# A change to a kernel

A Trainium2 kernel in raw Bass. Each change is traced through the code before it is run; then its result is given, and at the end why.

## The inputs

The reference program's inputs, by name, type and shape:

~~~text
x: float32 [12500, 256]
src: int32 [212500]
dst: int32 [212500]
L0_gnn_W: float32 [8, 256, 32]
L0_gnn_a_src: float32 [8, 32, 1]
L0_gnn_a_dst: float32 [8, 32, 1]
L0_ffn_Wr: float32 [256, 8]
L0_ffn_br: float32 [8]
L0_ffn_W1: float32 [8, 256, 256]
L0_ffn_b1: float32 [8, 256]
L0_ffn_g1: float32 [8, 256]
L0_ffn_be1: float32 [8, 256]
L0_ffn_m1: float32 [8, 256]
L0_ffn_v1: float32 [8, 256]
L0_ffn_W2: float32 [8, 256, 256]
L0_ffn_b2: float32 [8, 256]
L0_ffn_g2: float32 [8, 256]
L0_ffn_be2: float32 [8, 256]
L0_ffn_m2: float32 [8, 256]
L0_ffn_v2: float32 [8, 256]
L0_ffn_Wo: float32 [8, 256, 256]
L0_ffn_bo: float32 [8, 256]
L1_gnn_weight: float32 [512, 256]
L1_gnn_bias: float32 [256]
L1_ffn_gate_w: float32 [256, 8]
L1_ffn_gate_b: float32 [8]
L1_ffn_w1: float32 [8, 256, 1024]
L1_ffn_b1: float32 [8, 1024]
L1_ffn_w2: float32 [8, 1024, 256]
L1_ffn_b2: float32 [8, 256]
~~~

## The kernel

This version passes the check below. Parts that the changes do not touch are left out, as marked.

~~~python
import math
from contextlib import ExitStack
import concourse.bass as bass
from concourse import mybir
FP32 = mybir.dt.float32
BF16 = mybir.dt.bfloat16
F32R = mybir.dt.float32r
I32 = mybir.dt.int32
U32 = mybir.dt.uint32
ALU = mybir.AluOpType
ACT = mybir.ActivationFunctionType
AX = mybir.AxisListType
ADD, SUB, MUL, MAX, MIN = ALU.add, ALU.subtract, ALU.mult, ALU.max, ALU.min
REDUCE_MAX = bass.bass_isa.ReduceOp.max
P = 128
N = 12500
D = 256
KB = D // P
# ... lines 19 to 24 left out
NT = -(-N // P)
# ... lines 26 to 34 left out
EROWS = RB * P + PADR
# ... lines 36 to 42 left out
WT = 18
THIRDS = 6
TT = WT // THIRDS
WIN0 = 2 * VT
OVER0 = 3 * VT
QUARTERS = (5, 4, 5, 4)
STARTS = (0, 5, 9, 14)
OT = 2
# ... lines 51 to 56 left out
TC = 256
# ... lines 58 to 67 left out
def build(nc, a, out, scratch):
    top = ExitStack()
    with top:
        def sem(ctx, name, pool_dma=False):
            if pool_dma:
                return top.enter_context(nc.semaphore(name))
            one = ctx.enter_context(nc.semaphore(name))
# ... lines 75 to 86 left out
        def sbuf(ctx, name, shape, dt=FP32):
            return ctx.enter_context(nc.sbuf_tensor(name, shape, dt))
        def psum(ctx, name, shape=(P, 512), dt=FP32):
# ... lines 90 to 123 left out
def prepare(nc, a, k, scratch, ctx, sem, sbuf, psum):
# ... lines 125 to 155 left out
    with nc.Block() as block:
        @block.gpsimd
        def _(gp):
# ... lines 159 to 162 left out
            gp.iota(iota_i[:, :], [[1, RB * P]], base=0, channel_multiplier=0).then_inc(consts, 1)
            gp.iota(node0_i[:, :], [[P - 1, 2]], base=0, channel_multiplier=P).then_inc(consts, 1)
            gp.memset(k["ident"][:, :], 0.0).then_inc(consts, 1)
            gp.wait_ge(consts, 3)
            gp.affine_select(out=k["ident"][:, :], in_=k["ident"][:, :], compare_op=ALU.not_equal, fill=1.0,
                             base=0, pattern=[[-1, P]], channel_multiplier=1).then_inc(consts, 1)
# ... lines 169 to 176 left out
        def _(sp):
# ... lines 178 to 188 left out
            for name in ("dst", "src"):
                to = scratch[name + "_p"]
                sp.dma_start(to[0:full].rearrange("(b r c) -> r b c", r=P, c=P), raw[name][:, :, :]).then_inc(listed, 16)
                sp.dma_start(to[full:EROWS * P].rearrange("(r c) -> r c", c=P), pad[name][:, :]).then_inc(listed, 16)
# ... lines 193 to 197 left out
            for i, to in enumerate((lows, highs)):
                sp.dma_start(to[:, :], ends_d[i:i + 1, :].to_broadcast([P, RB * P])).then_inc(spread, 16)
            sp.wait_ge(listed, 64)
        @block.vector
        def _(v):
# ... lines 203 to 214 left out
            step(nc.vector.tensor_copy(k["iota"][:, :], iota_i[:, 0:P]))
# ... lines 216 to 232 left out
            step(nc.vector.scalar_tensor_tensor(in2[:, 0, :], k["iota"][:, :], -float(P), in1[:, 0, :], ADD, MUL))
            step(nc.vector.scalar_tensor_tensor(in2[:, 1, :], k["iota"][:, :], 1.0, in1[:, 1, :], ADD, MUL))
# ... lines 235 to 237 left out
            nc.vector.scalar_tensor_tensor(span[:, :], tiles[:, :], float(P), span[:, :], MUL, ADD).then_inc(span_ok, 1)
# ... lines 239 to 252 left out
def project_attention(nc, a, k, scratch, ctx, sem, sbuf, psum):
# ... lines 254 to 271 left out
    const = sem(ctx, "a_const")
# ... lines 273 to 287 left out
    passed = sem(ctx, "a_passed")
# ... lines 289 to 292 left out
        for par in range(2):
# ... lines 294 to 296 left out
    with nc.Block() as block:
# ... lines 298 to 343 left out
        def _(gp):
            gp.memset(mhalf[:, :], -0.5).then_inc(const, 1)
            gp.wait_ge(const, 1)
# ... lines 347 to 383 left out
        def _(s):
# ... lines 385 to 387 left out
            def body(g, i, par, last):
                s.wait_ge(h_out[par], i * 16 + 16)
                for j in range(GT + 1):
                    if j < GT:
# ... lines 392 to 394 left out
                        nc.scalar.copy(xT[b][:, :], ps_t[b][:, 0:D]).then_inc(xT_ok, 1)
# ... lines 396 to 404 left out
                s.dma_start(rows(scratch["tab_s"], g), k["sd"][:, bass.ds(g * GT, GT), 0:H]).then_inc(s_out, 16)
# ... lines 406 to 412 left out
def hold(eng, passed):
    eng.sem_inc(passed, 1)
def node_numbers(nc, k, v, node_no, nodes_ok, passed):
    for par in range(2):
        nc.vector.tensor_scalar(node_no[par][:, :], k["iota"][:, :], float((par - 2) * P), None, ADD).then_inc(nodes_ok, 1)
    def start(n, par):
        v.wait_ge(nodes_ok, n + 1)
        nc.vector.tensor_scalar(node_no[par][:, :], node_no[par][:, :], float(2 * P), None, ADD).then_inc(nodes_ok, 1)
        v.wait_ge(nodes_ok, n + 3)
# ... lines 422 to 425 left out
class Split:
# ... lines 427 to 432 left out
    def at(self, *index):
# ... lines 434 to 442 left out
        self.n, self.half, self.par = n, half, par
# ... lines 444 to 447 left out
def bounds(nc, a, k, scratch, ctx, sem, sbuf, psum):
# ... lines 449 to 466 left out
    ones = sbuf(ctx, "b_ones", [P, P])
# ... lines 468 to 478 left out
    dstb = sbuf(ctx, "b_dst", [P, WT * P], I32)
    ST = sbuf(ctx, "b_ST", [P, 2, TT, P])
# ... lines 481 to 496 left out
    const, exps_in, q_ok, pp_ok, pp_out, blank_ok, blanked = map(s_, (
# ... lines 498 to 502 left out
    staged, ST_ok, z_ps, z_dv, z_done, dv, passed = map(s_, ("staged", "ST_ok", "z_ps", "z_dv", "z_done", "dv", "passed"))
# ... lines 504 to 511 left out
    def scans(eng, name, window):
# ... lines 513 to 522 left out
        def rest():
            eng.wait_ge(list_ok, 1)
            count = eng.value_load(blist[0:1, P:P + 1], min_val=1, max_val=NT)
            with eng.Fori(0, count) as it:
                tile(eng.value_load(blist[0:1, bass.ds(it, 1)], min_val=0, max_val=NT - 1))
        return first, rest
    with nc.Block() as block:
        @block.sync
        def _(sp):
# ... lines 532 to 539 left out
            def window(r, n, w):
                sp.wait_ge(z_done, r * THIRDS + THIRDS)
                hold(sp, passed)
                e0 = sp.value_load(k["visits"][0:1, bass.ds(n, 1)], min_val=0, max_val=ET * P)
# ... lines 544 to 546 left out
                at = sp.snap(edge, min_val=0, max_val=EROWS * P - WT * P)
                sp.dma_start(src[:, :], scratch["src_p"][bass.ds(at, WT * P)].rearrange("(p c) -> p c", c=WT)).then_inc(staged, 16)
                sp.dma_start(dstb[:, :], scratch["dst_p"][bass.ds(at, WT * P)].rearrange("(x c) -> x c", x=1)
                             .to_broadcast([P, WT * P])).then_inc(staged, 16)
# ... lines 551 to 567 left out
        def _(gp):
            gp.memset(mhalf[:, :], -0.5).then_inc(const, 1)
            gp.memset(ones[:, :], 1.0).then_inc(const, 1)
            gp.memset(tri[:, :], 1.0).then_inc(const, 1)
            gp.iota(node_i[:, :], [[P, NT]], base=0, channel_multiplier=1).then_inc(const, 1)
            gp.wait_ge(const, 4)
            gp.affine_select(out=tri[:, :], in_=tri[:, :], compare_op=ALU.is_gt, fill=0.0,
                             base=0, pattern=[[1, P]], channel_multiplier=-1).then_inc(const, 1)
# ... lines 576 to 580 left out
            def window(r, n, w):
                gp.wait_ge(staged, r * 32 + 32)
# ... lines 583 to 594 left out
        def _(v):
# ... lines 596 to 605 left out
            v.wait_ge(const, 5)
# ... lines 607 to 612 left out
            step(nc.vector.tensor_scalar(tail[:, :], k["iota"][0:1, :], -float(NT), None, ADD))
            step(nc.vector.scalar_tensor_tensor(cand[:, 0:NT], row[:, 0:NT], one[1][:, :], tail[:, 0:NT], ALU.is_equal, MUL))
            step(nc.vector.tensor_reduce(na[:, :], cand[:, 0:NT], AX.X, MIN))
            step(nc.vector.tensor_scalar(na[:, :], na[:, :], float(NT), None, ADD))
# ... lines 617 to 623 left out
            nc.vector.memset(far[:, :], float(FAR)).then_inc(blank_ok, 1)
# ... lines 625 to 629 left out
            def window(r, n, w):
                v.wait_ge(staged, r * 32 + 32)
                hold(v, passed)
                def build(t):
                    nc.vector.tensor_tensor(
                        ST[:, t % 2, :, :],
                        dstb[:, :].rearrange("q (p c) -> q c p", c=WT)[:, t * TT:(t + 1) * TT, :],
                        node[:, bass.ds(n, 1)].rearrange("p (x y) -> p x y", x=1).to_broadcast([P, TT, P]),
                        ALU.is_equal).then_inc(ST_ok, 1)
# ... lines 639 to 658 left out
            def highest(i, to):
                nc.vector.tensor_reduce(zm[:, i:i + 1], zrun[:, :, :].rearrange("p t h -> p (t h)"), AX.X, MAX).then_inc(zm_ok, 1)
                v.wait_ge(zm_T, i + 1)
                step(nc.vector.tensor_reduce(to[:, :], ps_u[0:1, i * P:(i + 1) * P], AX.X, MAX))
# ... lines 663 to 675 left out
            def make_list(i, to):
# ... lines 677 to 680 left out
                nc.vector.tensor_scalar(hot[0:NT, :], k["iota"][0:NT, :], cc[0:NT, 1:2], cc[0:NT, 0:1], ALU.is_equal, MUL)\
# ... lines 682 to 684 left out
                if i == 0:
                    step(nc.vector.tensor_scalar(tail[:, :], k["iota"][0:1, :], tot[:, 0:1], float(NT), ALU.is_ge, MUL))
                    step(nc.vector.tensor_tensor(to[:, 0:P], ps_l[0:1, 8:8 + P], tail[:, :], ADD))
                else:
                    step(nc.vector.tensor_copy(to[:, 0:P], ps_l[0:1, 8:8 + P]))
                nc.vector.tensor_scalar(to[:, P:P + 1], tot[:, 0:1], 1.0, None, MAX).then_inc(list_ok if i else dv, 1)
# ... lines 691 to 700 left out
            nc.vector.scalar_tensor_tensor(cand[:, 0:NT], k["iota"][0:1, 0:NT], na[:, :], cand[:, 0:NT], ALU.not_equal, MUL)\
# ... lines 702 to 714 left out
        def _(pe):
# ... lines 716 to 722 left out
            pe.wait_ge(const, 5)
            def make_list(i, of):
                if i:
                    pe.wait_ge(cand_ok, 1)
                nc.tensor.matmul(ps_l[0:NT, 0:1], of[0:1, 0:NT], ones[0:1, 0:1], start=True, stop=True).then_inc(col_ps, 1)
# ... lines 728 to 731 left out
                nc.tensor.matmul(ps_l[0:1, 8 + P:9 + P], cc[0:NT, 0:1], ones[0:NT, 0:1], start=True, stop=True).then_inc(list_ps, 1)
            def window(r, n, w):
                for t in range(THIRDS):
                    pe.wait_ge(ST_ok, r * THIRDS + (t + 1))
                    hold(pe, passed)
                    for j in range(TT):
                        last = nc.tensor.matmul(ps_z[t % 2][:, j * 16:j * 16 + H + 1], ST[:, t % 2, j, :],
                                                an[:, bass.ds(n, 1), :].rearrange("p x c -> p (x c)"), start=True, stop=True)
# ... lines 740 to 752 left out
            nc.tensor.matmul(ps_b[0][:, 0:1], ones[0:1, 0:P], m_z[0:1, 0:1], start=True, stop=True).then_inc(m_all, 1)
        @block.scalar
        def _(s):
# ... lines 756 to 763 left out
            nc.scalar.activation(pp[:, :, H:2 * H], pp[:, :, 0:H], ACT.Exp, scale=LEAK).then_inc(pp_ok, 1)
# ... lines 765 to 767 left out
            for n in range(len(stages)):
                s.wait_ge(W_stage[n % 2], 32 * (n // 2 + 1))
                nc.scalar.copy(stages[n][0].at(*stage_part(n))[0], staged_w(n)).then_inc(W_high, 1)
# ... lines 771 to 775 left out
def overflow(nc, k, scratch, ctx, sem, sbuf, psum):
    node_i = sbuf(ctx, "o_node_i", [P, 2, NT + 1], I32)
    node = sbuf(ctx, "o_node", [P, 2, NT + 1])
    node_no = sbuf(ctx, "o_nodes", [P, P])
    src = sbuf(ctx, "o_src", [P, OT], I32)
    dst = sbuf(ctx, "o_dst", [P, OT], I32)
    dstb = sbuf(ctx, "o_dstb", [P, OT * P], I32)
    rows_ = sbuf(ctx, "o_rows", [P, OT, TA])
    S = sbuf(ctx, "o_S", [P, OT, P])
    ST = sbuf(ctx, "o_ST", [P, OT, P])
# ... lines 786 to 792 left out
    const, nodes_ok, staged, S_ok, E_ok, f_ok, w_ok, V_ok = map(s_, (
        "const", "nodes_ok", "staged", "S_ok", "E_ok", "f_ok", "w_ok", "V_ok"))
    summed, acc_ok, U_ok, kept, passed, node_ok = map(s_, ("summed", "acc_ok", "U_ok", "kept", "passed", "node_ok"))
    fetched = sem(ctx, "o_fetched", pool_dma=True)
    def pieces(eng, name, before, piece, after):
# ... lines 798 to 800 left out
        with eng.Fori(0, count) as it:
            n = eng.value_load(k["listed"][0:1, bass.ds(it, 1)], min_val=0, max_val=NT)
            many = eng.value_load(k["visits"][0:1, bass.ds(n + OVER0, 1)], min_val=1, max_val=ET)
# ... lines 804 to 808 left out
    with nc.Block() as block:
        @block.sync
        def _(sp):
            edge = sp.alloc_register("o_sp_edge")
            def piece(r, n, w):
                sp.wait_ge(summed, r + 1)
                hold(sp, passed)
                e0 = sp.value_load(k["visits"][0:1, bass.ds(n, 1)], min_val=0, max_val=ET * P)
# ... lines 817 to 820 left out
                at = sp.snap(edge, min_val=0, max_val=EROWS * P - OT * P)
                for to, name in ((src, "src_p"), (dst, "dst_p")):
                    sp.dma_start(to[:, :], scratch[name][bass.ds(at, OT * P)].rearrange("(p c) -> p c", c=OT)).then_inc(staged, 16)
                sp.dma_start(dstb[:, :], scratch["dst_p"][bass.ds(at, OT * P)].rearrange("(x c) -> x c", x=1)
                             .to_broadcast([P, OT * P])).then_inc(staged, 16)
            def after(it, n):
                sp.wait_ge(U_ok, it + 2)
                hold(sp, passed)
                sp.dma_start(scratch["over"][bass.ds(n * P, P), :], U[:, :]).then_inc(kept, 16)
# ... lines 830 to 833 left out
        def _(gp):
            gp.iota(node_i[:, 0, :], [[P, NT + 1]], base=0, channel_multiplier=0).then_inc(const, 1)
            gp.iota(node_i[:, 1, :], [[P, NT + 1]], base=0, channel_multiplier=1).then_inc(const, 1)
            def piece(r, n, w):
                gp.wait_ge(staged, r * 48 + 48)
# ... lines 839 to 844 left out
        def _(v):
            v.wait_ge(const, 2)
            nc.vector.tensor_copy(node[:, :, :], node_i[:, :, :]).then_inc(node_ok, 1)
            v.wait_ge(node_ok, 1)
            def before(it, n):
                nc.vector.tensor_tensor(node_no[:, :], k["iota"][:, :],
                                        node[:, 0, bass.ds(n, 1)].to_broadcast([P, P]), ADD).then_inc(nodes_ok, 1)
                v.wait_ge(nodes_ok, it + 1)
                hold(v, passed)
            def piece(r, n, w):
                v.wait_ge(staged, r * 48 + 48)
                hold(v, passed)
                nc.vector.tensor_tensor(
                    S[:, :, :], node_no[:, :].rearrange("p (x n) -> p x n", x=1).to_broadcast([P, OT, P]),
                    dst[:, :].rearrange("p (t y) -> p t y", y=1).to_broadcast([P, OT, P]), ALU.is_equal).then_inc(S_ok, 1)
                nc.vector.tensor_tensor(
                    ST[:, :, :], dstb[:, :].rearrange("q (p c) -> q c p", c=OT),
                    node[:, 1, bass.ds(n, 1)].rearrange("p (x y) -> p x y", x=1).to_broadcast([P, OT, P]), ALU.is_equal).then_inc(S_ok, 1)
                v.wait_ge(E_ok, r + 1)
# ... lines 864 to 882 left out
        def _(pe):
# ... lines 884 to 889 left out
            def piece(r, n, w):
                pe.wait_ge(S_ok, r * 2 + 2)
                hold(pe, passed)
                for j in range(OT):
                    last = nc.tensor.matmul(ps_e[:, j * 16:j * 16 + 2 * H], ST[:, j, :],
                                            k["q"][:, bass.ds(n, 1), :].rearrange("p x c -> p (x c)"), start=True, stop=True)
                last.then_inc(E_ok, 1)
# ... lines 897 to 904 left out
class Slot:
    def __init__(self, q, i):
        tile, self.c = divmod(i, 4)
        self.n = q.n * GM + (2 * GM + tile)
        self.a = q.n * NX + (2 * NX + i)
        self.par, self.side = tile % 2, i % 2
        self.size, self.first = QUARTERS[self.c], STARTS[self.c]
        self.exists = not isinstance(q.n, int) or 0 <= self.a < 4 * NT
def at_least(eng, one, count):
    if not (isinstance(count, int) and count <= 0):
        eng.wait_ge(one, count)
def attend_mix(nc, a, k, scratch, ctx, sem, sbuf, psum):
# ... lines 917 to 921 left out
    pair = range(2)
    big = max(QUARTERS)
    mhalf = sbuf(ctx, "mhalf4", [P, GM])
    ring = sbuf(ctx, "m_ring", [P, WT, TA])
    S = sbuf(ctx, "m_S", [P, WT, P], F32R)
    src = sbuf(ctx, "m_src", [P, WT], I32)
    dst = sbuf(ctx, "m_dst", [P, WT], I32)
    dstb = [sbuf(ctx, f"m_dstb{i}", [P, QUARTERS[i] * P], I32) for i in pair]
    ST = [sbuf(ctx, f"m_ST{i}", [P, QUARTERS[i], P]) for i in pair]
    Vf = sbuf(ctx, "m_V_full", [P, big, NA])
# ... lines 932 to 939 stand in the diff
    OV = sbuf(ctx, "mOV", [P, GM, NA])
    XL = OV[:, :, 0:D]
    XL2 = sbuf(ctx, "mXM", [P, GM, D])
    XF = sbuf(ctx, "mXT_full", [P, KB, T2])
    hf1, hf2 = (sbuf(ctx, f"m{n}_full", [P, KB, T2]) for n in ("h1", "h2"))
    XT = [Split(sbuf, ctx, f"mXT{i}", [P, KB, T2]) for i in pair]
    acc = [sbuf(ctx, f"macc{i}", [P, GM, D]) for i in pair]
    lg = [sbuf(ctx, f"mlg{i}", [P, GM, NX]) for i in pair]
    lm = [sbuf(ctx, f"mlm{i}", [P, GM]) for i in pair]
    ls = [sbuf(ctx, f"mls{i}", [P, GM]) for i in pair]
# ... lines 950 to 962 left out
    const = s_("const")
    staged = [s_(f"staged{c}") for c in range(4)]
    gathered = [sem(ctx, f"m_gathered{c}", pool_dma=True) for c in range(4)]
    nodes_ok, S_ok, E_ok, f_ok, w_ok, V_ok, summed, U_ok = map(s_, (
        "nodes_ok", "S_ok", "E_ok", "f_ok", "w_ok", "V_ok", "summed", "U_ok"))
    g_in = [s_(f"g_in{i}") for i in pair]
    g_free, over_ok, den_ok, rec_ok, att_ok, x1_ok = map(s_, ("g_free", "over_ok", "den_ok", "rec_ok", "att_ok", "x1_ok"))
    st_ok, mv_ok, ve_ok, rs_ok, xl_ok = map(s_, ("st_ok", "mv_ok", "ve_ok", "rs_ok", "xl_ok"))
    T_ok, XT_ok, lg_ps, lg_ok, lm_ok, ls_in, le_ok, ls_ok, lr_ok, wg_ok = map(s_, (
        "T_ok", "XT_ok", "lg_ps", "lg_ok", "lm_ok", "ls_in", "le_ok", "ls_ok", "lr_ok", "wg_ok"))
    wT_ps, wT_ok, bo_ps, acc_ok = map(s_, ("wT_ps", "wT_ok", "bo_ps", "acc_ok"))
# ... lines 974 to 979 stand in the diff
        body(Group(0, 0, 0), False, True)
        with eng.Fori(0, (Q - 5) // 2) as i:
            body(Group(i * 2 + 1, i, 1), True, True)
            body(Group(i * 2 + 2, i + 1, 0), True, True)
        for n in range(Q - 4, Q):
            body(Group(n, n // 2, n % 2), True, n < Q - 1)
    starts = (Group(-2, -1, 0), Group(-1, -1, 1))
    g0 = Group(0, 0, 0)
    last = Group(Q - 1, (Q - 1) // 2, 0)
    def rows(dram, q):
        return dram[bass.ds(q.n * T2, T2), :].rearrange("(t p) f -> p t f", p=P)
    with nc.Block() as block:
        @block.sync
        def _(sp):
            def stage(s):
                if not s.exists:
# ... lines 996 to 1002 stand in the diff
                for to, name in ((src, "src_p"), (dst, "dst_p")):
                    sp.dma_start(to[:, s.first:s.first + s.size], scratch[name][edges].rearrange("(p c) -> p c", c=s.size))\
                        .then_inc(staged[s.c], 16)
                sp.dma_start(dstb[s.side][:, 0:s.size * P], scratch["dst_p"][edges].rearrange("(x c) -> x c", x=1)
                             .to_broadcast([P, s.size * P])).then_inc(staged[s.c], 16)
            def load(q):
                at_least(sp, g_free, q.n - 1)
                hold(sp, passed)
                at_least(sp, T_ok, q.n)
                hold(sp, passed)
# ... lines 1013 to 1019 left out
            def body(q, before, after):
                for e in range(NX):
                    stage(Slot(q, e + 4))
# ... lines 1023 to 1026 left out
                    if e == 6:
                        sp.dma_start(scratch["buf"][bass.ds(q.n * (FILL * P), FILL * P), :].rearrange("(t p) f -> p t f", p=P),
                                     scratch["empty"].rearrange("p (x f) -> p x f", x=1).to_broadcast([P, FILL, XW])).then_inc(filled, 16)
            for i in range(4):
                stage(Slot(starts[0], i))
            load(g0)
            for q in starts:
                for e in range(NX):
                    stage(Slot(q, e + 4))
                    if q.n == -1 and e == 5:
                        load(Group(1, 0, 1))
            for i in pair:
                first_turn(sp, k, x2_out[i], 2)
            groups(sp, body)
            store(last, 2 * Q)
            sp.wait_ge(filled, 16 * Q)
            sp.wait_ge(x2_out[0], 32 * ((Q + 1) // 2) + 32)
            sp.wait_ge(x2_out[1], 32 * (Q // 2) + 32)
# ... lines 1045 to 1052 stand in the diff
                gp.wait_ge(staged[s.c], s.n * 48 + 48)
                hold(gp, passed)
                for j in range(s.first, s.first + s.size):
                    gp.indirect_dma_start(out=ring[:, j, :], out_offset=None, in_=scratch["tab_a"],
                                          in_offset=bass.IndirectOffsetOnAxis(ap=src[:, j:j + 1], axis=0)).then_inc(gathered[s.c], 16)
            def norm(count, b):
                gp.wait_ge(mv_ok, count * GM)
                hold(gp, passed)
                gp.tensor_scalar(ve[b][:, :], mv[b][:, :, 1], LN_EPS, None, ADD).then_inc(ve_ok, 1)
                gp.wait_ge(ve_ok, count)
                gp.tensor_tensor(rs[b][:, :], ve[b][:, :], mhalf[:, :], ALU.pow).then_inc(rs_ok, 1)
            def body(q, before, after):
                for e in range(NX):
                    gather(Slot(q, e + 3))
# ... lines 1067 to 1070 left out
            for i in range(3):
                gather(Slot(starts[0], i))
            for q in starts:
                for e in range(NX):
                    gather(Slot(q, e + 3))
                    if q.n == -1 and e == 1:
                        norm(1, 0)
            groups(gp, body)
            norm(2 * Q, 1)
        @block.vector
# ... lines 1081 to 1098 stand in the diff
                nc.vector.tensor_tensor(
                    S[:, s.first:s.first + s.size, :],
# ... lines 1101 to 1109 stand in the diff
                size = s.size
                v.wait_ge(E_ok, s.a + 1)
                v.wait_ge(gathered[s.c], s.n * (16 * size) + 16 * size)
                hold(v, passed)
                e = psE[s.side][:, 0:size * 16].rearrange("p (t c) -> p t c", t=size)
                got = ring[:, s.first:s.first + size, :]
                nc.vector.tensor_tensor(f[:, 0:size, :], e, got[:, :, D:TA], MUL).then_inc(f_ok, 1)
                v.wait_ge(f_ok, s.a + 1)
                hold(v, passed)
                to = Vf
                nc.vector.tensor_tensor(to[:, 0:size, D:NA], f[:, 0:size, 0:H], f[:, 0:size, H:2 * H], MAX).then_inc(w_ok, 1)
                v.wait_ge(w_ok, s.a + 1)
                hold(v, passed)
                nc.vector.tensor_tensor(
                    to[:, 0:size, 0:D].rearrange("p t (h o) -> p t h o", h=H),
                    got[:, :, 0:D].rearrange("p t (h o) -> p t h o", h=H),
                    to[:, 0:size, D:NA].rearrange("p t (h x) -> p t h x", x=1).to_broadcast([P, size, H, HD]),
                    MUL).then_inc(V_ok, 1)
            def low_V(s):
                if not s.exists:
# ... lines 1130 to 1132 left out
                V.lower(nc, Vf[:, 0:s.size, :], slice(0, s.size)).then_inc(V_low, 1)
            def low(x, full, ready, at, done):
                v.wait_ge(ready, at)
# ... lines 1136 to 1143 left out
            def low_XT(q):
                low(XT[q.par], XF, XT_ok, q.n + 1, XT_low)
# ... lines 1146 to 1152 left out
            def normed(src_, to, count, b):
                v.wait_ge(rs_ok, count)
                for j in range(GM):
                    nc.vector.tensor_scalar(to[:, j, :], src_[:, j, :], mv[b][:, j, 0:1], rs[b][:, j:j + 1], SUB, MUL)\
                        .then_inc(xl_ok, 1)
            def attended(q):
# ... lines 1159 to 1165 left out
                nc.vector.tensor_tensor(den[p][:, :, :], U[:, :, D:NA], corr[:, bass.ds(q.n * GM, GM), :], ADD)\
# ... lines 1167 to 1229 left out
            for i in range(2):
                build(Slot(starts[0], i))
            for q in starts:
                for e in range(NX):
                    low_V(Slot(q, e - 1))
                    weigh(Slot(q, e))
                    if q.n == -1:
                        if e == 1:
                            attended(g0)
                            front_start(g0, 1)
                        if e == 2:
                            front_end(g0, 1)
                        if e == 3:
                            low_XT(g0)
                            softmax_start(g0)
                        if e == 4:
                            softmax_end(g0)
                    build(Slot(q, e + 2))
            def body(q, before, after):
                for e in range(NX):
                    build(Slot(q, e + 2))
# ... lines 1251 to 1255 left out
                    low_V(Slot(q, e - 1))
                    weigh(Slot(q, e))
# ... lines 1258 to 1276 left out
                            softmax_start(q.next())
                        if e == 7:
                            softmax_end(q.next())
            groups(v, body)
            low_h2(last, NX - 1)
            add(last, NX - 1)
            back_start(last, 2 * Q)
            v.wait_ge(x2_out[1], 32 * (Q // 2) + 32)
            back_end(last, 2 * Q)
        @block.tensor
        def _(pe):
# ... lines 1288 to 1294 stand in the diff
                    last_i = nc.tensor.matmul(psE[s.side][:, j * 16:j * 16 + 2 * H], ST[s.side][:, j, :],
                                              k["q"][:, bass.ds(s.n, 1), :].rearrange("p x c -> p (x c)"), start=True, stop=True)
                last_i.then_inc(E_ok, 1)
# ... lines 1298 to 1303 stand in the diff
                hold(pe, passed)
                for j in range(s.size):
                    for i, part in enumerate(reversed(V.at(j))):
                        last_i = nc.tensor.matmul(ps_acc[s.par][:, 0:NA], S[:, s.first + j, :], part,
                                                  start=s.first + j + i == 0, stop=i == 1 and s.first + j == WT - 1)
                last_i.then_inc(summed, 1)
            def turn(q, x, count, done):
                pe.wait_ge(xl_ok, count * GM)
                for b in range(KB):
                    for j in range(GM):
# ... lines 1314 to 1316 left out
            def router(q):
                pe.wait_ge(XT_ok, q.n + 1)
                for j in range(GM):
                    for b in range(KB):
                        last_i = nc.tensor.matmul(psT[:, j * NX:(j + 1) * NX], XF[:, b, j * P:(j + 1) * P], Wr[:, b, :],
# ... lines 1322 to 1333 left out
            def layer1(q, e):
                at_least(pe, h1_ok, q.n * NX + e)
                hold(pe, passed)
                for m in range(KB):
                    last_i = products_of(nc, ps1[:, m * T2:(m + 1) * T2],
                                         [(W1.at(e, b, slice(m * P, (m + 1) * P)), XT[q.par].at(b)) for b in range(KB)])
                last_i.then_inc(p1_ok, 1)
            def layer2(q, e):
                at_least(pe, h2_ok, q.n * NX + e)
                pe.wait_ge(h1_low, q.n * NX + (e + 1))
                hold(pe, passed)
                for m in range(KB):
                    last_i = products_of(nc, ps2[:, m * T2:(m + 1) * T2],
                                         [(W2.at(e, b, slice(m * P, (m + 1) * P)), h1[e % 2].at(b)) for b in range(KB)])
                last_i.then_inc(p2_ok, 1)
            def layer3(q, e):
                at_least(pe, y_ok, q.n * (NX * GM) + e * GM)
                pe.wait_ge(h2_low, q.n * NX + (e + 1))
                hold(pe, passed)
                for j in range(GM):
                    last_i = products_of(nc, psY[:, j * D:(j + 1) * D],
                                         [(h2.at(b, slice(j * P, (j + 1) * P)), Wo.at(e, b)) for b in range(KB)])
                last_i.then_inc(y_ps, 1)
            hand_out(Slot(starts[0], 0))
            for q in starts:
                for e in range(NX):
                    hand_out(Slot(q, e + 1))
                    if q.n == -1 and e == 3:
                        turn(g0, XL, 1, T_ok)
                        router(g0)
                    sum_up(Slot(q, e - 1))
            def body(q, before, after):
# ... lines 1366 to 1368 left out
                for e in range(NX):
                    if 0 < e < NX - 1:
                        layer1(q, e + 1)
                    hand_out(Slot(q, e + 1))
# ... lines 1373 to 1376 left out
                    if e == 5 and after:
                        pe.wait_ge(acc_ok, q.n + 1)
                        turn(q.next(), XL, q.n * 2 + 2, T_ok)
                    if e == 6 and after:
                        router(q.next())
                    if e == 0:
                        sum_up(Slot(q, -1))
# ... lines 1384 to 1386 left out
                    if e:
                        sum_up(Slot(q, e - 1))
            groups(pe, body)
            layer3(last, NX - 1)
        @block.scalar
        def _(s):
            def copy_sum(at, q, j):
                if not at.exists:
                    return
                s.wait_ge(summed, at.a + 1)
# ... lines 1397 to 1402 stand in the diff
                s.wait_ge(V_ok, at.a + 1)
                at_least(s, summed, at.a)
                hold(s, passed)
                nc.scalar.copy(V.at(slice(0, at.size))[0], Vf[:, 0:at.size, :]).then_inc(V_high, 1)
            def relu1(q, e):
                s.wait_ge(p1_ok, q.n * NX + (e + 1))
                at_least(s, h1_low, q.n * NX + e)
                hold(s, passed)
                for m in range(KB):
                    c = e * KB + m
                    ins = nc.scalar.activation(hf1[:, m, :], ps1[:, m * T2:(m + 1) * T2], ACT.Relu,
                                               bias=bn_b[0][:, c:c + 1], scale=bn_s[0][:, c:c + 1])
                ins.then_inc(h1_ok, 1)
            def relu2(q, e):
                s.wait_ge(p2_ok, q.n * NX + (e + 1))
                at_least(s, y_ps, q.n * NX + e)
                hold(s, passed)
                for m in range(KB):
                    c = e * KB + m
                    for part in (h2.high, hf2):
                        ins = nc.scalar.activation(part[:, m, :], ps2[:, m * T2:(m + 1) * T2], ACT.Relu,
                                                   bias=bn_b[1][:, c:c + 1], scale=bn_s[1][:, c:c + 1])
                ins.then_inc(h2_ok, 1)
            def copy_turned(q, to, full, ready, done):
                s.wait_ge(ready, q.n + 1)
                for part in (to.high, full):
                    ins = nc.scalar.copy(part[:, :, :].rearrange("p b t -> p (b t)"), psT[:, :])
                ins.then_inc(done, 1)
            def exps(q):
                s.wait_ge(ls_in, q.n + 1)
                nc.scalar.activation(lg[q.par][:, :, :], lg[q.par][:, :, :], ACT.Exp).then_inc(le_ok, 1)
# ... lines 1434 to 1452 stand in the diff
                copy_sum(Slot(q, -1), q.next(), 1)
# ... lines 1454 to 1459 stand in the diff
                    high_V(Slot(q, e))
                    if e == 4:
                        copy_sum(Slot(q, 3), q.next().next(), 0)
                    if e == 5 and after:
                        copy_turned(q.next(), XT[1 - q.par], XF, T_ok, XT_ok)
            groups(s, body)
def mean_route(nc, a, k, scratch, out, ctx, sem, sbuf, psum):
    pair = range(2)
    T = MS + MM
    NR = D + 1
    rows_ = [sbuf(ctx, f"eb_rows{i}", [P, T, NR]) for i in pair]
    src_s = [sbuf(ctx, f"eb_src{i}", [P, MS], I32) for i in pair]
    dst_s = [sbuf(ctx, f"eb_dst{i}", [P, MS], I32) for i in pair]
    src_m = [sbuf(ctx, f"eb_src_m{i}", [P, MM], I32) for i in pair]
    dst_m = [sbuf(ctx, f"eb_dst_m{i}", [P, MM], I32) for i in pair]
    node_no = [sbuf(ctx, f"eb_nodes{i}", [P, P]) for i in pair]
# ... lines 1476 to 1478 left out
    bias = sbuf(ctx, "rbias", [P, D])
    tri_f = sbuf(ctx, "tri_f", [P, P])
    tri = sbuf(ctx, "tri", [P, P], BF16)
    ones = sbuf(ctx, "ones", [P, P], BF16)
    e_i = sbuf(ctx, "e_i", [P, NX], I32)
    e_less = sbuf(ctx, "e_less", [P, NX])
    tok_i = sbuf(ctx, "tok_i", [P, 1], I32)
# ... lines 1486 to 1495 left out
    rd, ss, t1, rn, ve, t2, rs = map(small, ("rd", "ss", "t1", "rn", "ve", "t2", "rs"))
    st, mv = small("st", 6), small("mv", 2)
    lg, ex, pr, eq, cm = (small(n, NX) for n in ("lg", "ex", "pr", "eq", "cm"))
    lm, nm, es, er, first, pos, over = map(small, ("lm", "nm", "es", "er", "first", "pos", "over"))
    oh = small("oh", NX, BF16)
    before_ = [small(f"before{i}", NX, BF16) for i in pair]
    slot_i = [small(f"slot_i{i}", 1, I32) for i in pair]
# ... lines 1503 to 1512 left out
    staged = [s_(f"staged{i}") for i in pair]
# ... lines 1514 to 1516 left out
    S_ok, used, nodes_ok, acc_ok, acc_free = map(s_, ("S_ok", "used", "nodes_ok", "acc_ok", "acc_free"))
# ... lines 1518 to 1522 left out
    w_in, const, tok_ok, ss_ok, x3_ok = map(s_, ("w_in", "const", "tok_ok", "ss_ok", "x3_ok"))
    o_ok, xl_ok, T_ok, xT_ok, lg_ps, le_in, le_ok, oh_ok, cum_ps, slot_ok = map(s_, (
        "o_ok", "xl_ok", "T_ok", "xT_ok", "lg_ps", "le_in", "le_ok", "oh_ok", "cum_ps", "slot_ok"))
    G_ok, TG_ok, GT_ok = map(s_, ("G_ok", "TG_ok", "GT_ok"))
    dv, tot_ps, tot_ok, passed, blank = map(s_, ("dv", "tot_ps", "tot_ok", "passed", "blank"))
    def tiles(eng, name, tile):
        seen = [eng.alloc_register(f"{name}_{par}") for par in pair]
        for par in pair:
            eng.reg_mov(seen[par], 0)
        def one(n, half, par):
            def minis(body):
                count = eng.value_load(k["visits"][0:1, bass.ds(n + MINI0, 1)], min_val=1, max_val=ET)
# ... lines 1535 to 1538 left out
        for par in pair:
# ... lines 1540 to 1543 left out
        for par in pair:
# ... lines 1545 to 1547 left out
    def rows(dram, n):
        return dram[bass.ds(n * P, P), :]
    with nc.Block() as block:
        @block.sync
        def _(sp):
# ... lines 1553 to 1555 left out
            sp.dma_start(bias[:, :], a["L1_gnn_bias"].rearrange("(x e) -> x e", x=1).to_broadcast([P, D])).then_inc(w_in, 16)
            edge = sp.alloc_register("r_sp_edge")
            def stage(n, par):
                e0 = sp.value_load(k["visits"][0:1, bass.ds(n, 1)], min_val=0, max_val=ET * P)
                sp.wait_ge(used, n * MC + MC)
                hold(sp, passed)
                for to, name in ((src_s, "src_p"), (dst_s, "dst_p")):
                    sp.dma_start(to[par][:, :], scratch[name][bass.ds(e0, MS * P)].rearrange("(p c) -> p c", c=MS))\
                        .then_inc(staged[par], 16)
            def tile(n, half, par, minis):
                if not (isinstance(n, int) and n == NT - 1):
                    stage(n + 1, 1 - par)
                sp.reg_mov(edge, sp.value_load(k["visits"][0:1, bass.ds(n, 1)], min_val=0, max_val=ET * P))
# ... lines 1569 to 1573 left out
                def mini(g, it):
                    sp.wait_ge(m_used[par], g + 1)
                    hold(sp, passed)
                    for to, name in ((src_m, "src_p"), (dst_m, "dst_p")):
                        sp.dma_start(to[par][:, :], scratch[name][bass.ds(sp.snap(edge, min_val=0, max_val=EROWS * P - MM * P), MM * P)]
# ... lines 1579 to 1584 left out
        def _(gp):
            gp.memset(ones[:, :], 1.0).then_inc(const, 1)
            gp.memset(tri_f[:, :], 1.0).then_inc(const, 1)
            gp.iota(e_i[:, :], [[1, NX]], base=-NX, channel_multiplier=0).then_inc(const, 1)
            gp.iota(tok_i[:, :], [[P, 1]], base=0, channel_multiplier=1).then_inc(const, 1)
            gp.wait_ge(const, 4)
            gp.affine_select(out=tri_f[:, :], in_=tri_f[:, :], compare_op=ALU.is_gt, fill=0.0,
                             base=0, pattern=[[1, P]], channel_multiplier=-1).then_inc(const, 1)
            gp.wait_ge(blank, 4)
            def fetch(to, par, j, index, done):
                gp.indirect_dma_start(out=rows_[par][:, to, 0:D], out_offset=None, in_=scratch["tab_b"],
# ... lines 1596 to 1602 left out
            def tile(n, half, par, minis):
                gp.wait_ge(staged[par], half * 32 + 32)
# ... lines 1605 to 1622 left out
        def _(v):
            v.wait_ge(const, 5)
            nc.vector.tensor_copy(tri[:, :], tri_f[:, :]).then_inc(tok_ok, 1)
            nc.vector.tensor_copy(e_less[:, :], e_i[:, :]).then_inc(tok_ok, 1)
            for par in pair:
                nc.vector.tensor_scalar(tok[par][:, :], tok_i[:, :], float((par - 2) * P), None, ADD).then_inc(tok_ok, 1)
                nc.vector.memset(rows_[par][:, :, D:NR], 1.0).then_inc(blank, 1)
                nc.vector.memset(before_[par][:, :], 0.0).then_inc(blank, 1)
            start = node_numbers(nc, k, v, node_no, nodes_ok, passed)
            v.wait_ge(w_in, 64)
            v.wait_ge(tok_ok, 4)
            def incident(to, dst, par, n):
                return nc.vector.tensor_tensor(
                    to, node_no[par][:, :].rearrange("p (x n) -> p x n", x=1).to_broadcast([P, n, P]),
                    dst.rearrange("p (t y) -> p t y", y=1).to_broadcast([P, n, P]), ALU.is_equal)
            def build(n, half, par):
                start(n, par)
                v.wait_ge(staged[par], half * 32 + 32)
                hold(v, passed)
                for c in range(MC):
                    incident(S[par][:, c * MW:(c + 1) * MW, :], dst_s[par][:, c * MW:(c + 1) * MW], par, MW).then_inc(S_ok, 1)
            def finish(n, half, par):
# ... lines 1645 to 1650 left out
                def root(x, t, y):
                    step(nc.vector.tensor_scalar(y[:, :].bitcast(I32), x[:, :].bitcast(I32), -0.5, ROOT0, MUL, ADD))
# ... lines 1653 to 1663 left out
                step(nc.vector.tensor_tensor(X2[par][:, :], X2[par][:, :], bias[:, :], ADD))
# ... lines 1665 to 1678 left out
                nc.vector.tensor_scalar(tok[par][:, :], tok[par][:, :], float(2 * P), None, ADD).then_inc(tok_ok, 1)
# ... lines 1680 to 1695 left out
                step(nc.vector.scalar_tensor_tensor(eq[:, :], pr[:, :], XR[par][:, 2 * D:2 * D + 1], e_less[:, :], ALU.is_equal, MUL))
                step(nc.vector.tensor_reduce(first[:, :], eq[:, :], AX.X, MIN))
                nc.vector.tensor_scalar(oh[:, :], e_less[:, :], first[:, :], None, ALU.is_equal).then_inc(oh_ok, 1)
# ... lines 1699 to 1704 left out
                step(nc.vector.tensor_scalar(over[:, :], pos[:, :], float(CAP), float(FAR), ALU.is_ge, MUL))
                step(nc.vector.scalar_tensor_tensor(pos[:, :], pos[:, :], float(NX * SLOTS), over[:, :], ADD, ADD))
                nc.vector.scalar_tensor_tensor(slot_i[par][:, :], first[:, :], float(SLOTS), pos[:, :], MUL, ADD).then_inc(slot_ok, 1)
# ... lines 1708 to 1727 left out
            nc.vector.tensor_scalar(cf[:, :], ps_l[0:1, 0:NX], float(CAP), 1.0 / TC, MIN, MUL).then_inc(tot_ok, 1)
# ... lines 1729 to 1733 left out
        def _(pe):
# ... lines 1735 to 1757 left out
            def turn(n, par):
# ... lines 1759 to 1762 left out
                last.then_inc(T_ok, 1)
# ... lines 1764 to 1769 left out
            def position(n, par):
# ... lines 1771 to 1773 left out
                nc.tensor.matmul(ps_c[:, 0:NX], ones[:, :], before_[par][:, :], start=False, stop=True).then_inc(cum_ps, 1)
            def tile(n, half, par, minis):
                pe.wait_ge(acc_free, n + 1)
                for c in range(MC):
# ... lines 1778 to 1780 left out
                    pe.wait_ge(S_ok, n * MC + (c + 1))
# ... lines 1782 to 1811 left out
            nc.tensor.matmul(ps_l[0:1, 0:NX], ones[:, 0:1], before_[NT % 2][:, :], start=True, stop=True).then_inc(tot_ps, 1)
        @block.scalar
        def _(s):
# ... lines 1815 to 1817 left out
            def body(n, half, par, last=False):
                s.wait_ge(TG_ok, n + 1)
                s.sem_inc(acc_free, 1)
                nc.scalar.copy(GT_[:, :, :].rearrange("p b t -> p (b t)"), ps_g[:, :]).then_inc(GT_ok, 1)
                s.wait_ge(o_ok, n + 1)
                hold(s, passed)
                nc.scalar.activation(sq[:, :], ps_o[:, 0:D], ACT.Square, accum_out=ss[:, :]).then_inc(ss_ok, 1)
# ... lines 1825 to 1829 left out
                s.wait_ge(T_ok, n + 1)
                nc.scalar.copy(xT[:, :], ps_t[:, 0:D]).then_inc(xT_ok, 1)
                s.wait_ge(le_in, n + 1)
                hold(s, passed)
                nc.scalar.activation(ex[:, :], lg[:, :], ACT.Exp, bias=nm[:, :], accum_out=es[:, :]).then_inc(le_ok, 1)
# ... lines 1835 to 1841 left out
def experts(nc, a, k, scratch, out, ctx, sem, sbuf, psum):
    pair = range(2)
# ... lines 1844 to 1856 left out
    XT = Split(sbuf, ctx, "xxT", [P, KB, TC])
# ... lines 1858 to 1862 left out
    odd = sbuf(ctx, "xodd", [P, CT, D], I32)
    num = sbuf(ctx, "xnum", [P, CT, D])
    YR = sbuf(ctx, "xYR", [P, CT, D])
    tok = sbuf(ctx, "xtok", [P, CT], I32)
# ... lines 1867 to 1871 left out
    b_in, b_T, b_ok, bc_ok, b2_in, blank = map(s_, ("b_in", "b_T", "b_ok", "bc_ok", "b2_in", "blank"))
    w_in = [s_(f"w_in{i}") for i in pair]
    W_high, W_low, n_in, r_in, r_free = map(s_, ("W_high", "W_low", "n_in", "r_in", "r_free"))
    T_ok, xT_high, xT_low = map(s_, ("T_ok", "xT_high", "xT_low"))
    h_ps, h_ok, h_low, l2_ok, y_ps, y_ok = map(s_, ("h_ps", "h_ok", "h_low", "l2_ok", "y_ps", "y_ok"))
    dv, row_ok, row_free, passed = map(s_, ("dv", "row_ok", "row_free", "passed"))
# ... lines 1878 to 1886 left out
    def all_experts(eng, name, before, chunk, after):
# ... lines 1888 to 1890 left out
        def here():
# ... lines 1892 to 1913 left out
    with nc.Block() as block:
        @block.sync
        def _(sp):
# ... lines 1917 to 1921 left out
            def chunk(g, row, e, par, first):
                sp.wait_ge(T_ok, g + 1)
# ... lines 1924 to 1926 left out
                sp.dma_start(XB[:, bass.ds(g % 2, 1), :, :].rearrange("p x t f -> p (x t) f"), rows(row)[:, :, D:XW]).then_inc(r_in, 16)
            done = all_experts(sp, "x_sp", nothing, chunk, nothing)
            g = sp.snap(done, min_val=1, max_val=MOST)
            sp.wait_ge(T_ok, g + 1)
# ... lines 1931 to 1946 left out
        def _(v):
            v.sem_inc(y_ok, 1)
            nc.vector.memset(Y[:, :, :], 0.0).then_inc(blank, 1)
            nc.vector.memset(XB[:, 1, :, :], float(FAR)).then_inc(blank, 1)
# ... lines 1951 to 1958 left out
            def turned_low(at):
                v.wait_ge(xT_high, at)
                nc.vector.tensor_tensor(XT.low[:, :, :], ps_t[:, :].rearrange("p (b t) -> p b t", b=KB),
                                        XT.high[:, :, :].bitcast(FP32), SUB).then_inc(xT_low, 1)
# ... lines 1963 to 2010 left out
        def _(pe):
            pe.sem_inc(T_ok, 1)
# ... lines 2013 to 2017 left out
            def turn(loaded):
# ... lines 2019 to 2023 left out
                last.then_inc(T_ok, 1)
# ... lines 2025 to 2058 left out
        def _(s):
            def load(e, par):
                w1 = stage[par][:, 0:KB * FH].rearrange("p (k f) -> p k f", k=KB)
                w2 = stage[par][:, KB * FH:WF].rearrange("p (m f) -> p m f", m=FB)
                s.dma_start(w1, a["L1_ffn_w1"][bass.ds(e, 1), :, :].rearrange("x (k p) f -> p (x k) f", p=P)).then_inc(w_in[par], 16)
                s.dma_start(w2, a["L1_ffn_w2"][bass.ds(e, 1), :, :].rearrange("x (m p) f -> p (x m) f", p=P)).then_inc(w_in[par], 16)
            def raise_(par, n):
                nc.scalar.copy(piece(W[par].high, n), piece(stage[par], n)).then_inc(W_high, 1)
            def turned_high(at):
                s.wait_ge(T_ok, at)
                nc.scalar.copy(XT.high[:, :, :].rearrange("p b t -> p (b t)"), ps_t[:, :]).then_inc(xT_high, 1)
# ... lines 2070 to 2078 left out
            def before(e, i, par, g):
                s.wait_ge(h_ok, g * FB + 1)
                hold(s, passed)
                nc.scalar.copy(b1[par][:, :], b1T[:, bass.ds(e * FB, FB)]).then_inc(bc_ok, 1)
# ... lines 2083 to 2089 left out
            def before_last(e, i, par, g):
                s.wait_ge(h_ok, g * FB + 1)
                hold(s, passed)
                nc.scalar.copy(b1[par][:, :], b1T[:, bass.ds(e * FB, FB)]).then_inc(bc_ok, 1)
# ... lines 2094 to 2126 left out
def kernel(**inputs):
# ... lines 2128 to 2136 left out
    scratch = {n: nc.dram_tensor(n, s, FP32, kind="Internal").ap() for n, s in _SCRATCH.items()}
    scratch.update({n: nc.dram_tensor(n, s, I32, kind="Internal").ap() for n, s in _INT_SCRATCH.items()})
# ... lines 2139 to 2142 left out
~~~

## The check

Each version is built for the chip and then run in the instruction-level simulator with its race detector on. The run must end, and the outputs must be finite and agree with the reference within bounds. A version can fail by a data race, a semaphore race, a deadlock, NaN or inf, wrong values, a read of memory that it has not written, or a refusal by the build. The simulator fills memory that was never written with NaN and refuses most reads of bytes that still belong to an earlier tile.

## Change 1, to the kernel above

~~~diff
--- before.py
+++ after.py
@@ -932,8 +932,9 @@
     V = Split(sbuf, ctx, "m_V", [P, big, NA])
     f = sbuf(ctx, "m_f", [P, big, 2 * H])
     node_no = [sbuf(ctx, f"m_nodes{i}", [P, P]) for i in pair]
-    col_i = sbuf(ctx, "m_col_i", [P, 1], I32)
-    node_col = [sbuf(ctx, f"m_col{i}", [P, 1]) for i in pair]
+    col_i = sbuf(ctx, "m_col_i", [P, NT], I32)
+    ones = sbuf(ctx, "m_ones", [P, 1])
+    here = [sbuf(ctx, f"m_here{i}", [P, 1]) for i in pair]
     U = sbuf(ctx, "mU", [P, GM, NA])
     R = [sbuf(ctx, f"mR{i}", [P, GM, D]) for i in pair]
     den = [sbuf(ctx, f"mden{i}", [P, GM, H]) for i in pair]
@@ -974,6 +975,7 @@
     p1_ok, h1_ok, p2_ok, h2_ok, y_ps, y_ok = map(s_, ("p1_ok", "h1_ok", "p2_ok", "h2_ok", "y_ps", "y_ok"))
     x2_out = [s_(f"x2_out{i}") for i in pair]
     passed, filled = map(s_, ("passed", "filled"))
+    here_ok, sq_ok, ST_ok = map(s_, ("here_ok", "sq_ok", "ST_ok"))
     V_high, V_low = map(s_, ("V_high", "V_low"))
     h1_high, XT_low, h1_low, h2_low = map(s_, ("h1_high", "XT_low", "h1_low", "h2_low"))
     def groups(eng, body):
@@ -996,7 +998,7 @@
                     return
                 at_least(sp, V_ok, s.a - 3)
                 hold(sp, passed)
-                at_least(sp, S_ok, s.a * 2 - 2)
+                at_least(sp, ST_ok, s.a - 1)
                 hold(sp, passed)
                 e0 = sp.value_load(k["visits"][0:1, bass.ds(s.n, 1)], min_val=0, max_val=ET * P)
                 edges = bass.ds(e0 + s.first * P, s.size * P)
@@ -1045,8 +1047,9 @@
         @block.gpsimd
         def _(gp):
             gp.memset(mhalf[:, :], -0.5).then_inc(const, 1)
-            gp.iota(col_i[:, :], [[P, 1]], base=0, channel_multiplier=1).then_inc(const, 1)
-            gp.wait_ge(const, 2)
+            gp.iota(col_i[:, :], [[-P, NT]], base=0, channel_multiplier=-1).then_inc(const, 1)
+            gp.memset(ones[:, :], 1.0).then_inc(const, 1)
+            gp.wait_ge(const, 3)
             def gather(s):
                 if not s.exists:
                     return
@@ -1081,18 +1084,14 @@
         def _(v):
             for par in pair:
                 nc.vector.tensor_scalar(node_no[par][:, :], k["iota"][:, :], float((par - 2) * P), None, ADD).then_inc(nodes_ok, 1)
-            v.wait_ge(const, 2)
-            for par in pair:
-                nc.vector.tensor_scalar(node_col[par][:, :], col_i[:, :], float((par - 2) * P), None, ADD).then_inc(nodes_ok, 1)
             def build(s):
                 if not s.exists:
                     return
                 if s.c == 0:
-                    v.wait_ge(nodes_ok, s.n * 2 + 4)
+                    v.wait_ge(nodes_ok, s.n + 2)
                     hold(v, passed)
-                    for x in (node_no, node_col):
-                        nc.vector.tensor_scalar(x[s.par][:, :], x[s.par][:, :], float(2 * P), None, ADD).then_inc(nodes_ok, 1)
-                    v.wait_ge(nodes_ok, s.n * 2 + 6)
+                    nc.vector.tensor_scalar(node_no[s.par][:, :], node_no[s.par][:, :], float(2 * P), None, ADD).then_inc(nodes_ok, 1)
+                    v.wait_ge(nodes_ok, s.n + 3)
                 v.wait_ge(staged[s.c], s.n * 48 + 48)
                 at_least(v, summed, s.a - 3)
                 hold(v, passed)
@@ -1101,9 +1100,6 @@
                     node_no[s.par][:, :].rearrange("p (x n) -> p x n", x=1).to_broadcast([P, s.size, P]),
                     dst[:, s.first:s.first + s.size].rearrange("p (t y) -> p t y", y=1).to_broadcast([P, s.size, P]),
                     ALU.is_equal).then_inc(S_ok, 1)
-                nc.vector.tensor_scalar(
-                    ST[s.side][:, 0:s.size, :], dstb[s.side][:, 0:s.size * P].rearrange("q (p c) -> q c p", c=s.size),
-                    node_col[s.par][:, :], None, ALU.is_equal).then_inc(S_ok, 1)
             def weigh(s):
                 if not s.exists:
                     return
@@ -1288,7 +1284,7 @@
             def hand_out(s):
                 if not s.exists:
                     return
-                pe.wait_ge(S_ok, s.a * 2 + 2)
+                pe.wait_ge(ST_ok, s.a + 1)
                 at_least(pe, f_ok, s.a - 1)
                 hold(pe, passed)
                 for j in range(s.size):
@@ -1298,6 +1294,7 @@
             def sum_up(s):
                 if not s.exists:
                     return
+                pe.wait_ge(S_ok, s.a + 1)
                 pe.wait_ge(V_low, s.a + 1)
                 if s.c == 0:
                     at_least(pe, U_ok, s.n - 1)
@@ -1397,6 +1394,23 @@
                 at_least(s, x1_ok, q.n)
                 hold(s, passed)
                 nc.scalar.copy(U[:, j, :], ps_acc[at.par][:, 0:NA]).then_inc(U_ok, 1)
+            def mask(at):
+                if not at.exists:
+                    return
+                size = at.size
+                if at.c == 0:
+                    nc.scalar.copy(here[at.par][:, :], col_i[:, bass.ds(at.n, 1)]).then_inc(here_ok, 1)
+                    s.wait_ge(here_ok, at.n + 1)
+                    hold(s, passed)
+                s.wait_ge(staged[at.c], at.n * 48 + 48)
+                at_least(s, E_ok, at.a - 1)
+                hold(s, passed)
+                to = ST[at.side][:, 0:size, :]
+                nc.scalar.activation(to, dstb[at.side][:, 0:size * P].rearrange("q (p c) -> q c p", c=size), ACT.Square,
+                                     bias=here[at.par][:, :]).then_inc(sq_ok, 1)
+                s.wait_ge(sq_ok, at.a + 1)
+                hold(s, passed)
+                nc.scalar.activation(to, to, ACT.Relu, bias=ones[:, :], scale=-1.0).then_inc(ST_ok, 1)
             def high_V(at):
                 if not at.exists:
                     return
@@ -1434,19 +1448,23 @@
             def copy_weights(q):
                 s.wait_ge(wT_ps, q.n + 1)
                 nc.scalar.copy(wT[q.par][:, :, :].rearrange("e t p -> e (t p)"), psT[0:NX, 0:T2]).then_inc(wT_ok, 1)
+            s.wait_ge(const, 3)
+            for i in range(2):
+                mask(Slot(starts[0], i))
             for q in starts:
                 for e in range(NX):
-                    if q.n == -2 and e == 5:
+                    mask(Slot(q, e + 2))
+                    if q.n == -1 and e == 3:
+                        copy_turned(g0, XT[0], XF, T_ok, XT_ok)
+                        exps(g0)
+                    high_V(Slot(q, e))
+                    if q.n == -2 and e == 4:
                         copy_sum(Slot(starts[0], 3), g0, 0)
                     if q.n == -1:
-                        if e == 1:
+                        if e == 0:
                             copy_sum(Slot(starts[0], 7), g0, 1)
-                        if e == 3:
-                            copy_turned(g0, XT[0], XF, T_ok, XT_ok)
-                            exps(g0)
-                        if e == 5:
+                        if e == 4:
                             copy_sum(Slot(starts[1], 3), Group(1, 0, 1), 0)
-                    high_V(Slot(q, e))
             def body(q, before, after):
                 relu1(q, 0)
                 copy_weights(q)
@@ -1454,6 +1472,7 @@
                 for e in range(NX):
                     if e + 1 < NX:
                         relu1(q, e + 1)
+                    mask(Slot(q, e + 2))
                     if e == 7 and after:
                         exps(q.next())
                     relu2(q, e)
~~~

### Trace

1. The hunks, in order.
 - Buffers: `col_i` grows from [P,1] to [P,NT] I32; `ones` [P,1] and `here[2]` [P,1] are new; `node_col[2]` goes.
 - Semaphores: `here_ok`, `sq_ok`, `ST_ok` are new.
 - SP `stage`: the wait `S_ok >= 2a-2` becomes `ST_ok >= a-1`.
 - GpSimd: the iota gives negated node numbers, a memset of `ones` is added, `const` reaches 3.
 - Vector: the `node_col` setup and update go, `nodes_ok` counts one per tile, and `build` loses its `ST` write, so `S_ok` counts one per slot.
 - PE: `hand_out` waits on `ST_ok`; `sum_up` gains `S_ok >= a+1`.
 - Scalar: `mask` builds `ST` by Square then Relu; the prologue is reordered and `copy_sum` calls move; `mask(Slot(q, e + 2))` enters `body`.

2. Slot numbers. `a = q.n*NX + 2*NX + i` with NX = 8 (four slots per tile, two tiles). Group -2 gives a = i, group -1 gives 8+i, group 0 gives 16+i. Mask order on Scalar is 0, 1, then 2..9, 10..17, then 18 onward from `body`. Each slot comes once, so `sq_ok >= at.a+1` and `ST_ok` count exactly. NT = 98 makes the last slot 391; later ones return early on all engines by the same `exists`. In the dynamic loop q.n ends at Q-5 = 44 (Q = 49 from 98 tiles), so a ≤ 44*8+16+9 = 377, and no missing slot is run.

3. Is the mask arithmetic right? `col_i[p,n] = -128n - p`. The copy turns this into fp32, below 2^24 and exact. Square gives (dst - node)^2: 0 on a match, at least 1 otherwise. `Relu` with `scale=-1.0` and bias `ones` gives 1 or 0. The Trainium skill states that ACTIVATE computes func(scale*in+bias) with per-partition pointer operands, and lists both functions among the tightest precision budgets. A far padding number squared stays finite in fp32 for any int32. The result equals the removed `is_equal`.

4. New operands. `dstb[...]` viewed "q (p c) -> q c p" is [128,size,128] with partitions in dim 0, matching `ST[at.side][:, 0:size, :]`. Sides 0 and 1 hold 5 and 4 columns, and slots c = 0,2 need 5, c = 1,3 need 4. Bias operands are fp32 [P,1]. Reading I32 in an activation relies on input conversion; the Trainium skill gives fp32 internal compute, but does not list int32 input for this engine. `bass.ds(at.n,1)` on Scalar resembles `b1T[:, bass.ds(e * FB, FB)]`.

5. First writes. `ones` and `col_i` are written on GpSimd, each incrementing `const`; Scalar runs `s.wait_ge(const, 3)` before the first `mask`. Three increments exist in the printed lines, so 3 means all have ended. Vector loses its `const` wait, but no longer reads `col_i`; `mhalf` is read by GpSimd after `gp.wait_ge(const, 3)`.

6. Scalar read-after-write. `here` is followed by `s.wait_ge(here_ok, at.n + 1)`: tile 0 waits 1, tile 97 waits 98. The in-place `to` is followed by `sq_ok >= a+1`. Both are completion increments on the producer.

7. `ST` reuse. `mask(a)` waits `E_ok >= a-1`, thus `hand_out(a-2)` is done reading the same side. For a = 2 that is 1; for a = 0,1 the wait is dropped. `hand_out` waits `ST_ok >= a+1`. Both directions are guarded.

8. `dstb` reuse. `stage(a)` waits `ST_ok >= a-1`, meaning mask(a-2) is complete. Its Square, the only reader, precedes that Relu through `sq_ok`.

9. `dst` reuse: the removed `S_ok` wait also guarded `dst`, read by `build(a-4)` in the same columns. Does anything still order it? `at_least(sp, V_ok, s.a - 3)` means `weigh(a-4)` finished, issued on Vector after `build(a-4)`. The Trainium skill calls the Vector queue strict FIFO and says the next op does not start until the pipe empties; its stale-data warning concerns a later same-engine read of fresh output, not this write after a finished read. Besides, `weigh` waits on its own `f_ok` and `w_ok` first. The race closes there.

10. `S` and the node numbers. `sum_up` now waits `S_ok >= a+1`; `build` still waits `summed >= a-3`, freeing slot a-4's columns. `nodes_ok`: 2 initially, tile 0 waits 2, increments, waits 3; tile 97 waits 99, then 100. Counts agree.

11. Does the prologue lock up? Stage(2) needs `ST_ok` 1 and stage(3) needs 2, from masks 0 and 1. Mask(2) needs `E_ok` 1, from hand_out(0). High_V(0) needs weigh(0), which needs that and its gather. Mask(3) needs hand_out(1), issued at PE e=0. In general mask(a+2) needs hand_out(a), which sits behind sum_up(a-3) and weigh(a-2), both fed by earlier Scalar work; stage(a+2) needs mask(a) and weigh(a-2), also earlier.

12. Moved `copy_sum`. At q=-2, e=4 it follows high_V(4), which itself waits `summed >= 4`; sum_up(3) follows hand_out(5), whose mask ran at e=3. At q=-1, e=0, slot 7 follows high_V(8), which needs `summed >= 8`; Vector's `attended(g0)` comes later, at e=1. At e=4, slot 11 follows high_V(12), likewise; `U` is guarded by `x1_ok >= 1`. `sum_up` of tiles 2, 3 and 4 needs `U_ok` 1, 2 and 3, all delivered before those turns.

13. `copy_turned(g0)` at q=-1, e=3 follows mask(13). PE issues hand_out(12), then `turn`; mask(12) ran at e=2. `exps` waits on `softmax_start`, behind weigh(11) and the router; weigh(11) needs high_V(10), done at e=2. No cycle.

14. Body, middle trip. Scalar at e runs `relu1(e+1)`, then mask(e+2), needing hand_out(e) from PE's trip e-1. PE's hand_out(e+1) needs mask(e+1) from Scalar's trip e-1. At e=0, `copy_sum(Slot(q,-1))` runs before mask(2), but PE only needs hand_out(1), whose mask was the previous group's slot 9. Stage(e+4) needs mask(e+2), which does not depend on it. Last trip: masks return early. Parts of these bodies are left out; nothing printed forms a cycle.

15. Space: `col_i` adds 388 bytes per partition and `ones` a few; the total cannot be formed.

16. The weightiest question was `dst` reuse after the dropped `S_ok` wait, closed by `at_least(sp, V_ok, s.a - 3)`. The new `ST` sharing closes by `at_least(s, E_ok, at.a - 1)`. Remaining doubt lies in int32 activation input, space and omitted lines. The forecast is that the version will pass.

Verdict before the run: it passes the check (chance of passing: 84 in 100).

### Result

The version passed the check. It also gave the right result on a Trainium2 chip.

## Why change 1 passed

A near version deadlocked:

~~~text
DeadlockException: Deadlock detected!
simulate(): machine quiescent with 25 timeline(s) still parked — deadlock:
  Core 0: ACT waits for PE, PE waits for ACT.
  The program has branches, so an instruction said to be still to come may never run.
  Core 0: ACT is stuck at I-11519 (EventSemaphore, just before kernel.py:1420): m_summed (Sem219) is 10 and must be >= 11. PE I-7713 (Matmult, kernel.py:1304) would add 1, but comes 14 instructions after I-7697, where PE is stuck; 45 more instructions would add to it.
  Core 0: PE is stuck at I-7697 (Matmult, kernel.py:1318): m_XT_ok (Sem235)
~~~

From that version to this one:

~~~diff
--- before.py
+++ after.py
@@ -1455,4 +1455,7 @@
                 for e in range(NX):
                     mask(Slot(q, e + 2))
+                    if q.n == -1 and e == 3:
+                        copy_turned(g0, XT[0], XF, T_ok, XT_ok)
+                        exps(g0)
                     high_V(Slot(q, e))
                     if q.n == -2 and e == 4:
@@ -1461,7 +1464,4 @@
                         if e == 0:
                             copy_sum(Slot(starts[0], 7), g0, 1)
-                        if e == 3:
-                            copy_turned(g0, XT[0], XF, T_ok, XT_ok)
-                            exps(g0)
                         if e == 4:
                             copy_sum(Slot(starts[1], 3), Group(1, 0, 1), 0)
~~~

The riskiest place is Scalar's trip q = -1, e = 3. PE's trip there issues `hand_out` of slot 12, then `turn(g0, XL, 1, T_ok)`, then `router(g0)`, and only then `sum_up` of slot 10. `router` begins with `pe.wait_ge(XT_ok, q.n + 1)`, here 1, and only `copy_turned(g0, ...)` on Scalar gives it. `high_V` of slot 11 waits `at_least(s, summed, at.a)`, that is 11, and the eleventh `summed` comes from `sum_up` of slot 10.

In the near version `copy_turned` stood after `high_V`. Its message shows that cycle: ACT with `m_summed` at 10, needing 11; PE I-7697 stuck on `m_XT_ok`, 14 instructions before I-7713, which would add the missing 1.

This version puts `copy_turned` and `exps` ahead of `high_V(Slot(q, e))`. `copy_turned` needs `T_ok`, which needs `hand_out` of slot 12 and its mask from e = 2. `exps` needs `ls_in`, reached through `low_XT`, the router and `weigh` of slot 11; the printed parts need no more than `high_V` of slot 10, also done at e = 2.

The rule comes from the code and the message: on each engine's in-order stream, whatever supplies another engine's wait must precede a wait that this other engine meets only afterwards.

The trace in hindsight. The forecast was right. Step 13 decided it: it places `copy_turned` against PE's `turn` and finds that `exps` is behind weigh(11) and the router, and that weigh(11) needs `high_V(10)`, done at e=2. It does not say that `sum_up` of slot 10 stands behind `router(g0)`, the edge that makes the order necessary, and step 16 named `dst` reuse as weightiest.

Step 9 is false in "the next op does not start until the pipe empties": the skill's Vector page adds that a next op that is not held starts earlier. Step 2's bound of 377 holds for `mask` and `build` but not for `stage`, which, at `Slot(q, e + 4)`, reaches 379, still below 392. The other numbers recount correctly.

Steps 14 and 15 rested partly on left-out lines. The result settles space in the build, int32 activation input in the simulator and, by the right chip result, on the chip; no cycle arose in the left-out lines in the simulated run.

To carry over. When one engine's stream is reordered, compare each wait with the other engine's order at the same trip: here the copy that PE's `router` needs must precede the Scalar wait on a `sum_up` issued after that `router`.
